# A change to a kernel

A Trainium2 kernel in raw Bass. Each change is traced through the code before it is run; then its result is given, and at the end why.

## The inputs

The reference program's inputs, by name, type and shape:

~~~text
L0_attn_x: float32 [2, 1024, 128]
L0_attn_ln_w: float32 [128]
L0_attn_ln_b: float32 [128]
L0_attn_qkv_w: float32 [384, 128]
L0_attn_qkv_b: float32 [384]
L0_attn_out_w: float32 [128, 128]
L0_attn_out_b: float32 [128]
L0_ffn_gate_w: float32 [128, 64]
L0_ffn_gate_b: float32 [64]
L0_ffn_w1: float32 [64, 128, 512]
L0_ffn_b1: float32 [64, 512]
L0_ffn_w2: float32 [64, 512, 128]
L0_ffn_b2: float32 [64, 128]
L1_attn_W_rvk: float32 [384, 128]
L1_attn_W_out: float32 [128, 128]
L1_attn_time_decay: float32 [128]
L1_attn_time_first: float32 [128]
L1_ffn_Wg: float32 [128, 8]
L1_ffn_W1: float32 [8, 128, 256]
L1_ffn_b1: float32 [8, 256]
L1_ffn_W2: float32 [8, 256, 128]
L1_ffn_b2: float32 [8, 128]
~~~

## The kernel

This version passes the check below. Parts that the changes do not touch are left out, as marked.

~~~python
from contextlib import ExitStack
import concourse.bass as bass
from concourse import mybir
ALU = mybir.AluOpType
ACT = mybir.ActivationFunctionType
AX = mybir.AxisListType.X
F32 = mybir.dt.float32
F16 = mybir.dt.float16
BF16 = mybir.dt.bfloat16
U32 = mybir.dt.uint32
I32 = mybir.dt.int32
P = 128
D = 128
LN_EPS = 1e-5
NORM_EPS = 1e-12
NEG_BIG = -1e38
def build(nc, x_d, ln_w_d, ln_b_d, qkv_w_d, qkv_b_d, out_w_d, out_b_d, gate_w_d, gate_b_d, w1_d, b1_d, w2_d, b2_d,
          rvk_w_d, rout_w_d, decay_d, first_d, wg_d, mw1_d, mb1_d, mw2_d, mb2_d, out_d):
    B, N, _ = x_d.shape
    T = B * N
    NT = T // P
    CH = 4
    NC = NT // CH
    BLK = CH * P
    HEADS, HD = 16, 8
    HG = 4
    NHG = HEADS // HG
    NG = NC * NHG
    KT_TILES = N // P
    VW = 16
    E0, TOPK, CAP, H0 = w1_d.shape[0], 3, 64, w1_d.shape[2]
    SLOTS = E0 * CAP
    NPAIR = E0 // 2
    E1, H1 = mw1_d.shape[0], mw1_d.shape[2]
    HC0 = H0 // P
    HC1 = H1 // P
    SCALE = float(HD) ** 0.5
    RING = 4
# ... lines 39 to 44 stand in the diff
    MOE_END = MOE_FROM + ROUND_TILES * ROUNDS
    def moe_step(n):
        return divmod(n - MOE_FROM, ROUND_TILES) if MOE_FROM <= n < MOE_END else (None, None)
    DOWN = {MOE_FROM + ROUND_TILES * (G + 1) + 2: G for G in range(ROUNDS)}
    def tokens_tile(g):
        n = KT_TILES * g + 1
        return n + 2 if n in DOWN else n + 1 if n - 1 in DOWN else n
    MIX_FROM = {1: 1, 2: 11, 3: 21}
    TOKENS = {tokens_tile(g): g for g in range(1, NG)}
    def tokens_issued(n):
        return sum(1 for at in TOKENS if at < n)
# ... lines 56 to 62 stand in the diff
    xn_rows = nc.dram_tensor("xn_rows", [T, D], F32, kind="Internal").ap()
    slot_out = nc.dram_tensor("slot_out", [SLOTS, D], F32, kind="Internal").ap()
    with ExitStack() as ctx:
        def sb(name, shape, dt=F32):
            return ctx.enter_context(nc.sbuf_tensor(name, shape, dt))
        def sem(name):
            return ctx.enter_context(nc.semaphore(name))
        RA = sb("region_a", [P, 11776])
        RB = sb("region_b", [P, 20480])
        def carve(region, at, words, dt=F32):
            v = region[:, at:at + words]
            return v if dt == F32 else v.bitcast(dt)
        X = carve(RA, 0, 2048).rearrange("p (t d) -> p t d", d=D)
        QKA = carve(RA, 2048, 4096).rearrange("p (s t d) -> p s t d", s=2, d=D)
        KS = carve(RA, 6144, 1024, F16).rearrange("p (n w d) -> p n w d", w=4, d=HD)
        QS = carve(RA, 7168, 1024, F16).rearrange("p (n w d) -> p n w d", w=4, d=HD)
        LG = carve(RA, 8192, 1024).rearrange("p (t e) -> p t e", e=E0)
        TMP = carve(RA, 9216, 1024)
        EQ = carve(RA, 10240, 1536, BF16).rearrange("p (k t e) -> p k t e", k=TOPK, e=E0)
        RANK = carve(RA, 0, 1536, F16).rearrange("p (k t r) -> p k t r", k=TOPK, r=CAP)
        WHO = carve(RA, 6144, 1536, F16).rearrange("p (k t e) -> p k t e", k=TOPK, e=E0)
        RW = 2816
        ring_w1 = [carve(RA, RW * i, 1024).rearrange("p (e n) -> p e n", e=2) for i in range(RING)]
        ring_w2 = [carve(RA, RW * i + 1024, 1024).rearrange("p (e c d) -> p e c d", e=2, d=D) for i in range(RING)]
        b1_rows = carve(RA, 2048, 512)[0:E0].rearrange("e (m c) -> e c m", c=HC0)
        b1_cols = carve(RA, RW * 3 + 2048, HC0 * E0).rearrange("p (c e) -> p c e", e=E0)
        ring_b2 = carve(RA, 0, RW * RING).rearrange("p (i w) -> p i w", i=RING)[:, :, 2560:2688]
        ring_in = [carve(RA, RW * i + 2688, 128) for i in range(RING)]
        MW1 = carve(RA, 0, 2048).rearrange("p (e h) -> p e h", e=E1)
        MW2 = carve(RA, 2048, 2048).rearrange("p (e c d) -> p e c d", e=E1, d=D)
        KT = carve(RB, 0, 4096, F16).rearrange("p (g n) -> p g n", g=NHG)
        QT = carve(RB, 4096, 4096, F16).rearrange("p (g n) -> p g n", g=NHG)
# ... lines 95 to 111 left out
        before = sb("before", [P, P], BF16)
# ... lines 113 to 138 left out
        IXF = sb("top_if", [P, NT, TOPK])
        GE = sb("gates", [P, NT, TOPK])
        GS = sb("gate_sum", [P, NT])
        POS = sb("pos", [P, TOPK, NT])
        VAL = sb("valid", [P, TOPK, NT])
        SLF = sb("slot_f", [P, TOPK, NT])
        SLG = sb("slot_gather", [P, TOPK, NT], U32)
# ... lines 146 to 157 left out
        y_even, y_odd = XN[:].rearrange("p t d -> p (t d)")[:, 0:CH * TOPK * D], sb("y_rows", [P, CH * TOPK * D])[:]
        YGS = [r.rearrange("p (t k d) -> p t k d", k=TOPK, d=D) for r in (y_even, y_odd)]
# ... lines 160 to 166 left out
        XN2 = carve(STG, 0, 512).rearrange("p (t d) -> p t d", d=D)
        XN2T = carve(STG, 512, 2048).rearrange("p (c n) -> p c n", c=NC)
        GTT = XN[:].rearrange("p t d -> p (t d)")[:, CH * TOPK * D:CH * TOPK * D + BLK]
        OTT = KSL[:, 0:BLK]
        G8 = sb("g8", [P, NC, CH, E1])
        L8 = sb("l8", [P, CH, E1])
        P8 = sb("p8", [P, CH, E1])
        M8 = sb("m8", [P, CH, 8])
        I8 = sb("i8", [P, CH, 8], U32)
        I8F = sb("i8f", [P, CH, 2])
        S4 = sb("s4", [P, CH])
        WDEC = sb("w_decay", [P, 1])
        VN = sb("var_n", [P, CH])
        YN = sb("rstd_n", [P, CH])
        TN = sb("step_n", [P, CH])
        PP, AA, BB = (HB[:].rearrange("p i n -> p (i n)")[:, (BLK + 1) * i:(BLK + 1) * (i + 1)] for i in range(3))
        NEGW = sb("neg_w", [P, 1])
        ps = [ctx.enter_context(nc.psum_tensor(f"bank{i}", [P, 512], F32)) if i > 3 else None for i in range(8)]
        S = ctx.enter_context(nc.psum_tensor("scores", [P, HG, 512], F32))
        for i in range(4):
            ps[i] = S[:, i]
        AV = ps[4]
        DECAY, FIRST, LNW, LNB, VB = (COL[:, 16 + i:17 + i] for i in range(5))
        names = """w_in c_in l1_in mw_in y_out const_ready xn_out base_done pool_chain dve_chain
            var_ready std_ready xn_ready hvar_ready hstd_ready hscale_ready hn_ready w1_in wt_ps wt_sb xnt_ps xnt_sb hnt_ps ht_sb qkv_ps qkv_sb v_ps v_sb lg_ps lg_sb
            sq_ready nq_ready ns_ready inv_ready kn_ready qn_ready hi_k hi_q lo_k lo_q kt_ps qt_ps kt_sb qt_sb late_in late_sq late_std late_split late_ps late_sb
            qk_ready exp_done av_done a_evac ep_ps ep_used top_ready gexp_ready mask_ready count_ready slots_ready
            ranked inverted slot_ready b1_in b1_ps b1_sb b2_in bt_ps bt_sb up_done h_sb gelu_done htr_ps htr_sb down_done y_sb
            ot_ps ot_sb x1_ps x1_sb var2_ready std2_ready xn2_ready xn2t_ps xn2t_sb lg2_ps l8_ready p8_exp g_ready
            rvk_ps kx_sb vx_sb er_sb gt_ps gt_sb d_ready d_exp combined first_combined pool_wkv rw_ready decay_exp up2 relu_done down2 acc_done fin_ps fin_sb""".split()
        s = {n: sem(n) for n in names}
        x_in = [sem(f"x_in{c}") for c in range(NC)]
        ring_in_a = [sem(f"ring_a{i}") for i in range(RING)]
        ring_in_b = [sem(f"ring_b{i}") for i in range(RING)]
        ring_in_x = [sem(f"ring_x{i}") for i in range(RING)]
        gathered = [sem(f"gathered{c}") for c in range(NC)]
        out_done = [sem(f"out_done{i}") for i in range(2)]
        def chain(eng, name):
            count = [0]
            def link(ins):
                count[0] += 1
                ins.then_inc(s[name], 1)
                eng.wait_ge(s[name], count[0])
            return link
        block = ctx.enter_context(nc.Block())
        @block.sync
        def _(sp):
            for c in range(NC):
                sp.dma_start(X[:, CH * c:CH * c + CH, :], x_v[:, CH * c:CH * c + CH, :]).then_inc(x_in[c], 16)
            sp.dma_start(WL[:, 3], out_w_d).then_inc(s["w_in"], 16)
            sp.dma_start(qkv_b[:], qkv_b_d.partition_broadcast(P)).then_inc(s["c_in"], 16)
            for h in range(2):
                sp.dma_start(gate_w[:, h], gate_w_d).then_inc(s["c_in"], 16)
            sp.dma_start(gate_b[:], gate_b_d.partition_broadcast(P)).then_inc(s["c_in"], 16)
            sp.dma_start(out_b[:], out_b_d.partition_broadcast(P)).then_inc(s["c_in"], 16)
            for dst, src in ((WL1[:, 0:3], rvk_w_d.rearrange("(j p) d -> p j d", p=P)), (WL1[:, 3], rout_w_d),
                             (SMALL[0:16], mb1_d.rearrange("e (c p) -> (e c) p", p=P)),
                             (SMALL[16:17], decay_d.unsqueeze(0)), (SMALL[17:18], first_d.unsqueeze(0))):
                sp.dma_start(dst, src).then_inc(s["w1_in"], 16)
            sp.wait_ge(s["xn_ready"], NC)
            sp.dma_start(xn_rows.rearrange("(t p) d -> p t d", p=P), XN[:]).then_inc(s["xn_out"], 16)
            sp.dma_start(WG[:], wg_d).then_inc(s["l1_in"], 16)
            sp.dma_start(MB2[:], mb2_d).then_inc(s["l1_in"], 16)
            def load_up(m, i):
                sp.dma_start(ring_w1[i], w1_d[2 * m:2 * m + 2].rearrange("e p h -> p e h")).then_inc(ring_in_a[i], 16)
            def load_down(m, i):
                sp.dma_start(ring_w2[i].rearrange("p e c d -> p e (c d)"),
                             w2_d[2 * m:2 * m + 2].rearrange("e (p c) d -> p e (c d)", c=HC0)).then_inc(ring_in_b[i], 16)
            def load_shifts(G):
                for e in range(2):
                    first = 2 * RING * G + e
# ... lines 238 to 271 left out
        def _(pool):
# ... lines 273 to 292 left out
                pool.wait_ge(s["nq_ready"], c % 2 + 1)
                qk = QKA[:, :, CH * c:CH * c + CH, :].rearrange("p s t d -> p s (t d)")
                g.tensor_tensor(TMPs[c % 2].rearrange("p (s n) -> p s n", s=2), qk, qk, ALU.mult).then_inc(s["late_in"], 1)
            for c in range(EARLY):
                qa = QKA[:, 0, CH * c:CH * c + CH, :].rearrange("p t (h d) -> p (t h) d", d=HD)
                pool.wait_ge(s["inv_ready"], c + 1)
                g.tensor_tensor(qa, qa, NS[:, 0:64].unsqueeze(2).to_broadcast([P, CH * HEADS, HD]), ALU.mult).then_inc(s["qn_ready"], 1)
                if c == EARLY - 1:
                    late_squares(NC - 1)
                pool.wait_ge(s["hi_q"], c + 1)
                qs = QSs[c % 2]
                g.tensor_tensor(qs[:, :, 2:4, :], qa.unsqueeze(2).to_broadcast([P, CH * HEADS, 2, HD]), qs[:, :, 0:2, :],
                                ALU.subtract).then_inc(s["lo_q"], 1)
                if c == 0:
                    late_squares(EARLY)
            pool.wait_ge(s["xn_ready"], NC)
            for c in range(NC):
                rows = slice(CH * c, CH * c + CH)
                g.tensor_tensor(BASE[:, rows, :], X[:, rows, :], XN[:, rows, :], ALU.add).then_inc(s["base_done"], 1)
            for c in range(NC):
                rows = slice(CH * c, CH * c + CH)
                pool.wait_ge(s["base_done"], NC)
                g.tensor_tensor(BASE[:, rows, :], BASE[:, rows, :], out_b[:].unsqueeze(1).to_broadcast([P, CH, D]), ALU.add
                                ).then_inc(s["base_done"], 1)
            pool.wait_ge(s["xn_out"], 16)
            pool.wait_ge(s["slot_ready"], 1)
            pool.wait_ge(s["late_split"], 2 * (NC - EARLY))
            for m in range(NPAIR):
                if m >= RING and m % RING == 0:
                    pool.wait_ge(s["h_sb"], m)
                g.indirect_dma_start(ring_in[m % RING], None, xn_rows, bass.IndirectOffsetOnAxis(IDX[:, m:m + 1], 0),
                                     bounds_check=T - 1, oob_is_err=True).then_inc(ring_in_x[m % RING], 16)
# ... lines 325 to 333 stand in the diff
                pool.wait_ge(gathered[c], 16 * TOPK * CH)
                chunk = slice(CH * c, CH * c + CH)
                n = (TOPK + 1) * (c - 2)
                y = YGS[c % 2]
                g.tensor_tensor(y, y, GE[:, chunk, :].unsqueeze(3).to_broadcast([P, CH, TOPK, D]), ALU.mult
                                ).then_inc(s["combined"], 1)
                for k in range(TOPK):
                    pool.wait_ge(s["combined"], n + k + 1)
                    g.tensor_tensor(BASE[:, chunk, :], BASE[:, chunk, :], y[:, :, k, :], ALU.add).then_inc(s["combined"], 1)
            def mix(c):
                pool.wait_ge(s["d_ready"], 4 * c + 1)
                if c:
                    pool.wait_ge(s["rw_ready"], c)
                g.tensor_tensor(D2, KX, PP[:, 1:BLK + 1], ALU.subtract).then_inc(s["pool_wkv"], 1)
                pool.wait_ge(s["d_ready"], 4 * c + 3)
                g.tensor_tensor(F1, PP[:, 0:BLK], PM, ALU.subtract).then_inc(s["pool_wkv"], 1)
                pool.wait_ge(s["d_exp"], 4 * c + 2)
                pool.wait_ge(s["vx_sb"], c + 1)
                g.tensor_tensor(EV, D2, VX, ALU.mult).then_inc(s["pool_wkv"], 1)
                pool.wait_ge(s["d_exp"], 4 * c + 4)
                g.tensor_tensor(T1, F2, VX, ALU.mult).then_inc(s["pool_wkv"], 1)
            gather(0)
            pool.wait_ge(gathered[0], 16 * TOPK * CH)
            gather(1)
            mix(0)
            pool.wait_ge(s["first_combined"], 1)
            gather(2)
            combine(2)
            mix(1)
            pool.wait_ge(s["first_combined"], 2)
            gather(3)
            combine(3)
            mix(2)
            mix(3)
        @block.scalar
        def _(act):
            a = nc.scalar
            for dst, src in ((WL[:, 0:3], qkv_w_d.rearrange("(j p) d -> p j d", p=P)),
                             (LN_ROWS[0:1], ln_w_d.unsqueeze(0)), (LN_ROWS[1:2], ln_b_d.unsqueeze(0)),
                             (LN_ROWS[2:3], qkv_b_d[2 * D:3 * D].unsqueeze(0))):
                act.dma_start(dst, src).then_inc(s["w_in"], 16)
            def deviations(c):
                act.wait_ge(s["var_ready"], c + 1)
                a.activation(SD[:, CH * c:CH * c + CH], VE[:, CH * c:CH * c + CH], ACT.Sqrt).then_inc(s["std_ready"], 1)
            def deviations2(n, tiles):
                act.wait_ge(s["hvar_ready"], n)
                a.activation(RH[:, tiles], V2[:, tiles], ACT.Sqrt, bias=EPS[:]).then_inc(s["hstd_ready"], 1)
            def normed_rows(c):
                act.wait_ge(s["hscale_ready"], min(c, 2) + 1)
                for t in range(CH * c, CH * c + CH):
                    last = a.activation(HN[:, t, :], X[:, t, :], ACT.Identity, bias=NB[:, t:t + 1], scale=RH[:, t:t + 1])
                last.then_inc(s["hn_ready"], 1)
            def gate_cols(c):
                act.wait_ge(s["xnt_ps"], c + 1)
                if c >= 2:
                    act.wait_ge(s["lg_ps"], c - 1)
                a.activation(XNT[:, c % 2], ps[c % 2][:], ACT.Copy).then_inc(s["xnt_sb"], 1)
            def qkv_cols(c):
# ... lines 392 to 495 left out
            def gate_exps(c):
                act.wait_ge(s["l8_ready"], c + 1)
                a.activation(P8[:], L8[:], ACT.Exp).then_inc(s["p8_exp"], 1)
            def values_in(c):
                act.wait_ge(s["rvk_ps"], 3 * c + 2)
                a.activation(VX, ps[5][:], ACT.Copy).then_inc(s["vx_sb"], 1)
            def receptance(c):
                act.wait_ge(s["rvk_ps"], 3 * c + 3)
                a.activation(ER, ps[6][:], ACT.Exp, scale=-1.0).then_inc(s["er_sb"], 1)
            def gates_cols(c):
                act.wait_ge(s["gt_ps"], c + 1)
                a.activation(GTT[0:E1], ps[5][0:E1], ACT.Copy).then_inc(s["gt_sb"], 1)
            def state_exps(c):
                act.wait_ge(s["d_ready"], 4 * c + 2)
                a.activation(D1, D1, ACT.Exp).then_inc(s["d_exp"], 1)
                act.wait_ge(s["pool_wkv"], 4 * c + 1)
                a.activation(D2, D2, ACT.Exp).then_inc(s["d_exp"], 1)
            def output_exps(c):
                act.wait_ge(s["pool_wkv"], 4 * c + 2)
                a.activation(F1, F1, ACT.Exp).then_inc(s["d_exp"], 1)
                act.wait_ge(s["d_ready"], 4 * c + 4)
                a.activation(F2, F2, ACT.Exp).then_inc(s["d_exp"], 1)
            def relus(c, e):
                for k in range(HC1):
                    n = HC1 * (E1 * c + e) + k
                    act.wait_ge(s["up2"], n + 1)
                    if E1 * c + e >= 2 and k == 0:
                        act.wait_ge(s["down2"], E1 * c + e - 1)
                    a.activation(HS[:, e % 2, k], ps[2 * (e % 2) + k][:], ACT.Relu, bias=COL[:, HC1 * e + k:HC1 * e + k + 1]
                                 ).then_inc(s["relu_done"], 1)
            for n in range(TILES):
                exps(n, DOWN.get(n - 1))
# ... lines 528 to 540 stand in the diff
                if e + 1 < E1 * NC:
                    relus((e + 1) // E1, (e + 1) % E1)
                for y in range(1, NC):
                    x, at = y + 1, e - MIX_FROM[y]
                    if at == 0:
                        keys(y)
                    if at == 1:
                        gate_exps(y)
                        values_in(y)
                    if at == 2:
                        receptance(y)
                    if at == 3:
                        state_exps(y)
                        gates_cols(y)
                        if x < NC:
                            before_norm(x)
                    if at == 4:
                        output_exps(y)
                    if x < NC:
                        if at == 6:
                            sqrt2(x)
                        if at == 8:
                            after_norm(x)
        @block.vector
        def _(dve):
            link = chain(dve, "dve_chain")
            v = nc.vector
            def variances(c):
                dve.wait_ge(x_in[c], 16)
                for t in range(CH * c, CH * c + CH):
                    last = v.bn_stats(ST[:, t, :], X[:, t, :])
                link(last)
# ... lines 573 to 702 left out
            v.tensor_tensor(GE[:], MX[:, :, 0:TOPK], MX[:, :, 0:1].to_broadcast([P, NT, TOPK]), ALU.subtract
                            ).then_inc(s["top_ready"], 1)
            link(v.tensor_copy(IXF[:], IX[:, :, 0:TOPK]))
            for k in range(TOPK):
# ... lines 707 to 721 left out
            link(v.tensor_tensor(GE[:], GE[:], GS[:].unsqueeze(2).to_broadcast([P, NT, TOPK]), ALU.mult))
            def slots():
# ... lines 724 to 726 left out
                for k in range(TOPK):
# ... lines 728 to 737 left out
            def slot_hots():
                dve.wait_ge(s["ranked"], 1)
                for k in range(TOPK):
                    v.tensor_tensor(RANK[:, k], iota_e[:, 0:CAP].unsqueeze(1).to_broadcast([P, NT, CAP]),
                                    POS[:, k, :].unsqueeze(2).to_broadcast([P, NT, CAP]), ALU.is_equal)
                    v.tensor_tensor(WHO[:, k], EQ[:, k], TOK[:].unsqueeze(2).to_broadcast([P, NT, E0]), ALU.mult)
                v.tensor_tensor(GE[:], GE[:], VAL[:].rearrange("p k t -> p t k"), ALU.mult).then_inc(s["slots_ready"], 1)
            def slot_tokens():
                dve.wait_ge(s["inverted"], 1)
                v.tensor_copy(IDX[:], ps[6][:, 0:NPAIR]).then_inc(s["slot_ready"], 1)
            def moe_in(G):
                dve.wait_ge(s["bt_ps"], G + 1)
                if G:
                    dve.wait_ge(s["up_done"], RING * G)
                v.tensor_copy(BT, ps[5][:]).then_inc(s["bt_sb"], 1)
            def shift_cols():
                dve.wait_ge(s["b1_ps"], 1)
                dve.wait_ge(s["slots_ready"], 1)
                v.tensor_copy(b1_cols, ps[5][:, 0:HC0 * E0].rearrange("p (c e) -> p c e", e=E0)).then_inc(s["b1_sb"], 1)
                dve.wait_ge(s["b1_sb"], 1)
            def moe_h(G, i):
                dve.wait_ge(s["up_done"], RING * G + i + 1)
                if G:
                    dve.wait_ge(s["htr_ps"], RING * (G - 1) + i + 1)
                v.tensor_copy(HB[:, i], ps[5 + i % 2][:]).then_inc(s["h_sb"], 1)
            def moe_cols(G, i):
                dve.wait_ge(s["htr_ps"], RING * G + i + 1)
                if i == 0 and G:
                    dve.wait_ge(s["down_done"], G)
                first = 2 * (RING * G + i)
                v.tensor_tensor(HTS[:, i].rearrange("p (c e n) -> p c e n", c=HC0, n=CAP), ps[5 + i % 2][:].rearrange("p (c e n) -> p c e n", c=HC0, n=CAP),
                                b1_cols[:, :, first:first + 2].unsqueeze(3).to_broadcast([P, HC0, 2, CAP]), ALU.add).then_inc(s["htr_sb"], 1)
            def moe_y(G):
                dve.wait_ge(s["down_done"], G + 1)
                if G:
                    dve.wait_ge(s["y_out"], 16 * G)
                dve.wait_ge(s["b2_in"], 32 * (G + 1))
                v.tensor_tensor(Y, ps[7][:].rearrange("p (i d) -> p i d", d=D), ring_b2, ALU.add).then_inc(s["y_sb"], 1)
            def combine(c):
                dve.wait_ge(gathered[c], 16 * TOPK * CH)
                if c:
                    dve.wait_ge(s["first_combined"], c)
                for k in range(TOPK):
                    for t in range(CH * c, CH * c + CH):
                        last = v.scalar_tensor_tensor(BASE[:, t, :], YGS[c % 2][:, t - CH * c, k, :], GE[:, t, k:k + 1], BASE[:, t, :], ALU.mult, ALU.add)
                    if k < TOPK - 1:
                        link(last)
                last.then_inc(s["first_combined"], 1)
                dve.wait_ge(s["first_combined"], c + 1)
            def x1_norm(c):
                chunk = slice(CH * c, CH * c + CH)
                dve.wait_ge(s["x1_ps"], c + 1)
                if c >= 2:
                    dve.wait_ge(s["combined"], (TOPK + 1) * (c - 1))
                xs = BASE[:, chunk, :]
                v.tensor_tensor(xs, xs, ps[5][:].rearrange("p (t d) -> p t d", d=D), ALU.add).then_inc(s["x1_sb"], 1)
                dve.wait_ge(s["x1_sb"], c + 1)
                for t in range(CH):
                    last = v.bn_stats(ST[:, t, :], BASE[:, CH * c + t, :])
                link(last)
                for t in range(CH):
                    last = v.bn_aggr(MV[:, t, :], ST[:, t, :])
                link(last)
                if c >= 2:
                    v.tensor_scalar(MV[:, 0:CH, 1], MV[:, 0:CH, 1], LN_EPS, None, ALU.add).then_inc(s["var2_ready"], 1)
            def inverse_root():
                link(v.tensor_scalar(VN[:], MV[:, 0:CH, 1], LN_EPS, None, ALU.add))
                link(v.tensor_scalar(YN[:].bitcast(U32), VN[:].bitcast(U32), 1, None, ALU.logical_shift_right))
                link(v.tensor_scalar(YN[:].bitcast(I32), YN[:].bitcast(I32), -1.0, 1597463007.0, ALU.mult, ALU.add))
                for i in range(3):
                    link(v.scalar_tensor_tensor(TN[:], YN[:], -0.5, YN[:], ALU.mult, ALU.mult))
                    link(v.tensor_tensor(TN[:], TN[:], VN[:], ALU.mult))
                    link(v.scalar_tensor_tensor(YN[:] if i < 2 else RS[:, 0:CH], TN[:], 1.5, YN[:], ALU.add, ALU.mult))
            def x1_scale(c):
                if c >= 2:
                    dve.wait_ge(s["std2_ready"], c - 1)
                    link(v.reciprocal(RS[:, 0:CH], SD[:, 0:CH]))
                else:
                    inverse_root()
                if c:
                    dve.wait_ge(s["xn2t_ps"], c)
                for t in range(CH):
                    last = v.tensor_scalar(XN2[:, t, :], BASE[:, CH * c + t, :], MV[:, t, 0:1], RS[:, t:t + 1], ALU.subtract, ALU.mult)
                last.then_inc(s["xn2_ready"], 1)
            def attention_rows(c):
                dve.wait_ge(s["ot_ps"], c + 1)
                if c:
                    dve.wait_ge(s["x1_ps"], c)
                v.tensor_scalar(OTT, ps[6][:], VB, None, ALU.add).then_inc(s["ot_sb"], 1)
            def normed_cols(c):
                dve.wait_ge(s["xn2t_ps"], c + 1)
                v.tensor_copy(XN2T[:, c], ps[6][:]).then_inc(s["xn2t_sb"], 1)
# ... lines 830 to 832 left out
            def values_in(c):
                dve.wait_ge(s["rvk_ps"], 3 * c + 2)
                v.tensor_copy(VX, ps[5][:]).then_inc(s["vx_sb"], 1)
# ... lines 836 to 886 left out
            def time_mix_out(c):
                now = slice(0, BLK)
                dve.wait_ge(s["d_exp"], 4 * c + 4)
                v.tensor_tensor(NU, F1, AA[:, now], ALU.mult)
                link(v.tensor_tensor(DE, F1, BB[:, now], ALU.mult))
                link(v.tensor_tensor(DE, DE, F2, ALU.add))
                dve.wait_ge(s["pool_wkv"], 4 * c + 4)
                v.tensor_tensor(NU, NU, T1, ALU.add)
                dve.wait_ge(s["er_sb"], c + 1)
                link(v.scalar_tensor_tensor(DE, ER, 1.0, DE, ALU.add, ALU.mult))
            def time_mix_end(c):
                link(v.reciprocal(DE, DE))
                if c >= 2:
                    dve.wait_ge(s["fin_ps"], c - 1)
                v.tensor_tensor(RWT[c % 2], NU, DE, ALU.mult).then_inc(s["rw_ready"], 1)
# ... lines 902 to 910 left out
            def mixed(c):
                dve.wait_ge(s["fin_ps"], c + 1)
                xs = BASE[:, CH * c:CH * c + CH, :]
                v.tensor_tensor(xs, xs, ps[6][:].rearrange("p (t d) -> p t d", d=D), ALU.add).then_inc(s["fin_sb"], 1)
                dve.wait_ge(s["fin_sb"], c + 1)
# ... lines 916 to 918 left out
            for n in range(TILES):
# ... lines 920 to 932 left out
                    slot_hots()
                if n == 18:
                    late_cols(0, 2)
                    late_split(3, 1)
                    late_split(3, 0)
                if n == 22:
                    slot_tokens()
                if n == 25:
                    late_cols(1, 2)
                if n == 27:
                    late_cols(2, 3)
                if n == 29:
                    late_cols(3, 3)
                    dve.wait_ge(s["late_sb"], 4)
                if n == 30:
                    shift_cols()
                if n == 31:
                    moe_in(0)
                if n - 1 in DOWN:
                    moe_y(DOWN[n - 1])
                if step == 0:
                    moe_h(G, 0)
                if step == 1:
                    for i in (1, 2, 3):
                        moe_h(G, i)
                if step == 3:
                    moe_cols(G, 0)
                if step == 4:
                    moe_cols(G, 1)
                    moe_cols(G, 2)
                if step == 5:
# ... lines 964 to 1012 stand in the diff
                        gates_in(y)
                    if at == 1:
                        gates(y)
                    if at == 2:
                        time_mix(y)
                    if at == 3:
                        time_mix_first(y)
                    if at == 4:
                        time_mix_states(y)
                    if x < NC:
                        if at == 5:
                            x1_norm(x)
                        if at == 7:
                            x1_scale(x)
                    if at == (6 if x < NC else 5):
                        time_mix_out(y)
                    if at == (8 if x < NC else 6):
                        time_mix_end(y)
                    if at == 9:
                        mixed(y)
        @block.tensor
        def _(pe):
            mm, tr = nc.tensor.matmul, nc.tensor.transpose
            def turn(src, c, bank, ready, done, freed):
                pe.wait_ge(s[ready], c + 1)
                if c >= 2:
                    pe.wait_ge(s[freed], c - 1)
                for j in range(CH):
                    last = tr(ps[bank][:, P * j:P * j + P], src[:, CH * c + j, :], ident[:])
                last.then_inc(s[done], 1)
            def turn_xn(c):
# ... lines 1044 to 1226 left out
            def invert():
                pe.wait_ge(s["slots_ready"], 1)
                pe.wait_ge(s["late_sb"], 1)
                for k in range(TOPK):
                    for t in range(NT):
                        for odd in range(2):
                            last = mm(ps[6][CAP * odd:CAP * odd + CAP, 0:NPAIR], RANK[:, k, t, :], WHO[:, k, t, odd:E0:2],
                                      start=(k == 0 and t == 0), stop=(k == TOPK - 1 and t == NT - 1), skip_group_check=True)
# ... lines 1235 to 1241 left out
            def attention_cols(c):
                pe.wait_ge(s["ep_used"], NHG * (c + 1))
                if c:
                    pe.wait_ge(s["er_sb"], c)
                for t in range(CH):
                    last = tr(ps[6][:, P * t:P * t + P], OH[:, c, t].rearrange("p g w -> p (g w)"), ident[:])
                last.then_inc(s["ot_ps"], 1)
            def attention_out(c):
                pe.wait_ge(s["ot_sb"], c + 1)
                if c:
                    pe.wait_ge(s["gt_sb"], c)
                for t in range(CH):
                    last = mm(ps[5][:, P * t:P * t + P], OTT[:, P * t:P * t + P], WT[:, 3, :], start=True, stop=True)
                last.then_inc(s["x1_ps"], 1)
            def normed(c):
                pe.wait_ge(s["xn2_ready"], c + 1)
                if c == 1:
                    pe.wait_ge(s["fin_sb"], 1)
                for t in range(CH):
                    last = tr(ps[6][:, P * t:P * t + P], XN2[:, t, :], ident[:])
                last.then_inc(s["xn2t_ps"], 1)
            def rvk(c, j, bank):
                mm(ps[bank][:], WT[:, j, :], XN2T[:, c, :], start=True, stop=True).then_inc(s["rvk_ps"], 1)
            def keys_logits(c):
                pe.wait_ge(s["xn2t_sb"], c + 1)
                if c:
                    pe.wait_ge(s["fin_sb"], c)
                rvk(c, 6, 6)
                for t in range(CH):
                    last = mm(ps[5][:, E1 * t:E1 * t + E1], XN2T[:, c, P * t:P * t + P], WG[:], start=True, stop=True)
                last.then_inc(s["lg2_ps"], 1)
            def values_in(c):
                pe.wait_ge(s["l8_ready"], c + 1)
                rvk(c, 5, 5)
            def receptance(c):
                pe.wait_ge(s["kx_sb"], c + 1)
                rvk(c, 4, 6)
            def gates_out(c):
                pe.wait_ge(s["g_ready"], c + 1)
                pe.wait_ge(s["vx_sb"], c + 1)
                for t in range(CH):
                    last = tr(ps[5][0:E1, P * t:P * t + P], G8[:, c, t, :], ident[:])
                last.then_inc(s["gt_ps"], 1)
# ... lines 1285 to 1323 left out
                    hidden(G, 0)
                if step == 4:
                    hidden(G, 1)
                    hidden(G, 2)
                if step == 5:
                    hidden(G, 3)
                    if G + 1 < ROUNDS:
                        slots_in(G + 1)
            pe.wait_ge(s["kt_sb"], EARLY)
            pe.wait_ge(s["qt_sb"], 1)
            pe.wait_ge(s["lg_sb"], NC)
            scores(0, 0, first=True)
            scores(0, 1, first=True)
            scores(1, 0)
            pe.wait_ge(s["l1_in"], 32)
            for n in range(TILES):
                if n == MOE_FROM:
                    pe.wait_ge(s["late_sb"], 2 * (NC - EARLY))
                if n + 2 == NHG * KT_TILES:
                    pe.wait_ge(s["qt_sb"], EARLY)
                tile(n)
                if n == 0:
                    next_queries()
                if n == 9:
                    counts()
                if n == 17:
                    late_turn(0)
                if n == 22:
                    invert()
                if n in (25, 27, 29):
                    late_turn((n - 23) // 2)
                if n == 30:
# ... lines 1356 to 1381 stand in the diff
                for k in range(HC1):
                    n = HC1 * (E1 * c + e) + k
                    if n >= 4:
                        pe.wait_ge(s["relu_done"], n - 3)
                    mm(ps[2 * (e % 2) + k][:], MW1[:, e, P * k:P * k + P], XN2T[:, c, :], start=True, stop=True).then_inc(s["up2"], 1)
            def down2(c, e):
                n = E1 * c + e
                pe.wait_ge(s["relu_done"], HC1 * (n + 1))
                if n >= 2:
                    pe.wait_ge(s["acc_done"], n - 1)
                for t in range(CH):
                    for k in range(HC1):
                        last = mm(ps[4 + 3 * (e % 2)][:, D * t:D * t + D], HS[:, e % 2, k, P * t:P * t + P], MW2[:, e, k, :],
                                  start=(k == 0), stop=(k == HC1 - 1))
                last.then_inc(s["down2"], 1)
            pe.wait_ge(s["mw_in"], 32)
            up2(0, 0)
            tokens_out(NG)
            for e in range(E1 * NC):
                if e + 1 < E1 * NC:
                    up2((e + 1) // E1, (e + 1) % E1)
# ... lines 1403 to 1410 stand in the diff
                        keys_logits(y)
                    if at == 1:
                        values_in(y)
                    if at == 2:
                        receptance(y)
                    if at == 3:
                        gates_out(y)
                        if x < NC:
                            attention_cols(x)
                    if x < NC:
                        if at == 4:
                            attention_out(x)
                        if at == 8:
                            normed(x)
                    if at == 9:
                        finish(y)
_INS = ["L0_attn_x", "L0_attn_ln_w", "L0_attn_ln_b", "L0_attn_qkv_w", "L0_attn_qkv_b", "L0_attn_out_w", "L0_attn_out_b",
        "L0_ffn_gate_w", "L0_ffn_gate_b", "L0_ffn_w1", "L0_ffn_b1", "L0_ffn_w2", "L0_ffn_b2", "L1_attn_W_rvk", "L1_attn_W_out",
        "L1_attn_time_decay", "L1_attn_time_first", "L1_ffn_Wg", "L1_ffn_W1", "L1_ffn_b1", "L1_ffn_W2", "L1_ffn_b2"]
def kernel(**inputs):
    import numpy as np
    import concourse.bacc as bacc
    from concourse.bass_utils import run_bass_kernel_spmd
    nc = bacc.Bacc("TRN2", target_bir_lowering=False, num_devices=1)
    arrays, args = {}, []
    for name in _INS:
        a = np.ascontiguousarray(inputs[name])
        arrays[f"in_{name}"] = a
        args.append(nc.dram_tensor(f"in_{name}", a.shape, mybir.dt.from_np(a.dtype), kind="ExternalInput").ap())
    args.append(nc.dram_tensor("out_0", inputs["L0_attn_x"].shape, F32, kind="ExternalOutput").ap())
    build(nc, *args)
    return run_bass_kernel_spmd(nc, [arrays], core_ids=[0]).results[0]["out_0"]
~~~

## The check

Each version is built for the chip and then run in the instruction-level simulator with its race detector on. The run must end, and the outputs must be finite and agree with the reference within bounds. A version can fail by a data race, a semaphore race, a deadlock, NaN or inf, wrong values, a read of memory that it has not written, or a refusal by the build. The simulator fills memory that was never written with NaN and refuses most reads of bytes that still belong to an earlier tile.

## Change 1, to the kernel above

~~~diff
--- before.py
+++ after.py
@@ -39,6 +39,7 @@
     ROUNDS = NPAIR // RING
     EARLY = N // BLK
     PBUF = 4
+    WINDOW = 4
     TILES = KT_TILES * NG
     ROUND_TILES = 6
     MOE_FROM = 4 * KT_TILES
@@ -56,7 +57,7 @@
     def downs_issued(n):
         return sum(1 for at in DOWN if at + 1 < n)
     LATE = (9, 17, 22, 25, 27, 29, 30)
-    MIXED = (94, 109, 111, 112, 120, 125)
+    MIXED = (89, 104, 106, 107, 115, 120)
     PAIRED = LATE + MIXED + tuple(range(MOE_FROM, MOE_END)) + (MOE_END + 2, MOE_END + 3)
     x_v = x_d.rearrange("b n d -> (b n) d").rearrange("(t p) d -> p t d", p=P)
     out_v = out_d.rearrange("b n d -> (b n) d").rearrange("(t p) d -> p t d", p=P)
@@ -325,9 +326,10 @@
             pool.wait_ge(s["y_out"], 16 * ROUNDS)
             def gather(c):
                 for t in range(CH * c, CH * c + CH):
-                    if t > CH * c:
-                        pool.wait_ge(gathered[c], 16 * TOPK * (t - CH * c))
                     for k in range(TOPK):
+                        n = TOPK * (t - CH * c) + k
+                        if n >= WINDOW:
+                            pool.wait_ge(gathered[c], 16 * (n - WINDOW + 1))
                         g.indirect_dma_start(YGS[c % 2][:, t - CH * c, k, :], None, slot_out, bass.IndirectOffsetOnAxis(SLG[:, k, t:t + 1], 0),
                                              bounds_check=SLOTS - 1, oob_is_err=True).then_inc(gathered[c], 16)
             def combine(c):
@@ -528,13 +530,13 @@
                 if n == 6:
                     act.wait_ge(s["top_ready"], 1)
                     a.activation(GE[:], GE[:], ACT.Exp).then_inc(s["gexp_ready"], 1)
+                if n == 108:
+                    gate_exps(0)
+                if n == 109:
+                    receptance(0)
+                if n == 110:
+                    state_exps(0)
                 if n == 113:
-                    gate_exps(0)
-                if n == 114:
-                    receptance(0)
-                if n == 115:
-                    state_exps(0)
-                if n == 118:
                     output_exps(0)
             relus(0, 0)
             for e in range(E1 * NC):
@@ -964,49 +966,49 @@
                     moe_cols(G, 3)
                     if G + 1 < ROUNDS:
                         moe_in(G + 1)
+                if n == 88:
+                    attention_rows(0)
                 if n == 93:
-                    attention_rows(0)
-                if n == 98:
                     combine(0)
-                if n == 100:
+                if n == 95:
                     x1_norm(0)
+                if n == 97:
+                    x1_scale(0)
                 if n == 102:
-                    x1_scale(0)
-                if n == 107:
                     normed_cols(0)
-                if n == 110:
+                if n == 105:
                     gates_in(0)
                     keys(0)
                     time_mix(0)
-                if n == 112:
+                if n == 107:
                     values_in(0)
-                if n == 113:
+                if n == 108:
                     gates(0)
-                if n == 114:
+                if n == 109:
                     time_mix_first(0)
-                if n == 116:
+                if n == 111:
                     gates_cols(0)
                     time_mix_states(0)
+                if n == 112:
+                    attention_rows(1)
+                if n == 113:
+                    time_mix_out(0)
+                if n == 116:
+                    combine(1)
                 if n == 117:
-                    attention_rows(1)
-                if n == 118:
-                    time_mix_out(0)
-                if n == 121:
-                    combine(1)
+                    time_mix_end(0)
+                if n == 119:
+                    x1_norm(1)
+                if n == 120:
+                    x1_scale(1)
                 if n == 122:
-                    time_mix_end(0)
-                if n == 124:
-                    x1_norm(1)
+                    mixed(0)
                 if n == 125:
-                    x1_scale(1)
-                if n == 127:
-                    mixed(0)
+                    normed_cols(1)
             evacuate(NG - 1)
             divide(NG - 1)
             for e in range(E1 * NC):
                 accumulate(e // E1, e % E1)
-                if e == 0:
-                    normed_cols(1)
                 for y in range(1, NC):
                     x, at = y + 1, e - MIX_FROM[y]
                     if at == 0:
@@ -1356,26 +1358,28 @@
                     shifts()
                 if n == 31:
                     slots_in(0)
-                if n == 92:
+                if n == 87:
                     attention_cols(0)
-                if n == 94:
+                if n == 89:
                     attention_out(0)
+                if n == 101:
+                    normed(0)
+                if n == 104:
+                    keys_logits(0)
                 if n == 106:
-                    normed(0)
-                if n == 109:
-                    keys_logits(0)
+                    values_in(0)
+                if n == 107:
+                    receptance(0)
+                if n == 110:
+                    gates_out(0)
                 if n == 111:
-                    values_in(0)
-                if n == 112:
-                    receptance(0)
+                    attention_cols(1)
                 if n == 115:
-                    gates_out(0)
-                if n == 116:
-                    attention_cols(1)
+                    attention_out(1)
                 if n == 120:
-                    attention_out(1)
-                if n == 125:
                     finish(0)
+                if n == 124:
+                    normed(1)
             for half in range(2):
                 values(TILES - 1, half)
             def up2(c, e):
@@ -1403,8 +1407,6 @@
                 if e == 1:
                     pe.wait_ge(s["ep_used"], NG)
                 down2(e // E1, e % E1)
-                if e == 0:
-                    normed(1)
                 for y in range(1, NC):
                     x, at = y + 1, e - MIX_FROM[y]
                     if at == 0:
~~~

### Trace

1. Hunks in order.
 - `WINDOW = 4` is added, a Python constant.
 - `MIXED` moves each entry down by 5; it feeds `PAIRED`.
 - `gather`: the wait on `gathered[c]` moves from once per tile `t` to once per DMA from `n = 4` on, with value `16 * (n - WINDOW + 1)`. It touches `YGS`, `SLG`, `slot_out` and `gathered[c]`.
 - Scalar: `gate_exps(0)`, `receptance(0)`, `state_exps(0)` and `output_exps(0)` move to tiles 108, 109, 110 and 113.
 - Vector: the chunk-0 and chunk-1 steps move by 5 tiles, and `normed_cols(1)` moves from after `accumulate(0, 0)` to tile 125. Banks 5 and 6 are touched.
 - Tensor: the same shift by 5, and `normed(1)` moves from the expert loop to tile 124, on bank 6.

2. Sizes needed for tracing. X has 2048 words, so NT = 16, T = 2048 and NC = 4. `LG` has 1024 words = 16 * E0, so E0 = 64, NPAIR = 32 and ROUNDS = 8. The tile numbers fit N = 1024: KT_TILES = 8, EARLY = 2, NG = 16, TILES = 128. Then MOE_FROM = 32, MOE_END = 80, and the last key of DOWN is 32 + 48 + 2 = 82, so `moe_y(7)` sits at tile 83.

3. Does the earlier start collide with the expert rounds on banks 5 and 6? The first moved step is `attention_cols(0)` at 87, after the last round's step at 79 and after `moe_y(7)` at 83. The rounds' `moe_h` and `moe_cols` reads of banks 5 and 6 precede `attention_rows(0)` on the vector queue, but the tensor write itself needs a wait. `attention_cols(0)` shows only `ep_used`. The last `hidden` is `hidden(7, 3)`, and the final down matmul at about tile 82 needs `htr_sb` from `moe_cols(7, 3)`; the body of that matmul is left out. The old tile 92 had the same printed predecessors in the same queue, all of them before 87 as well, so the shift removes none of them.

4. Is there a wait cycle in the chunk-0 chain? `ot_ps` 1 (PE 87) feeds vector 88; `ot_sb` feeds PE 89; `x1_norm(0)` runs at 95 and `x1_scale(0)` at 97; PE 101 transposes; vector 102 copies; PE 104 multiplies. Then `gates_in` and `keys` come at 105, `values_in` at PE 106, `receptance` at PE 107, scalar 108 to 110, `gates_out` at PE 110 and `gates_cols` at vector 111. Each producer keeps the lead in tiles it had before. `combine(0)` at vector 93 waits for `gathered[0]` = 16*3*4 = 192, which depends on `y_out` = 128 after `moe_y(7)` at 83, already earlier on that queue. No cycle appears in the printed part.

5. Chunk 1: `attention_cols(1)` at PE 111 waits `er_sb` 1 from scalar 109. `attention_out(1)` at PE 115 waits `ot_sb` 2 (vector 112) and `gt_sb` 1 (vector 111). `x1_norm(1)` at 119 waits `x1_ps` 2. `x1_scale(1)` at 120 waits `xn2t_ps` 1, so XN2 is not overwritten under the first transpose.

6. Does `normed(1)` at 124 overwrite bank 6 too early? `finish(0)` at PE 120 fills bank 6, `mixed(0)` at vector 122 reads it and increments `fin_sb`. `normed` has `if c == 1: pe.wait_ge(s["fin_sb"], 1)` and also waits `xn2_ready` 2. Both increments are issued by the vector queue at 122 and 120, before `normed_cols(1)` at 125 waits `xn2t_ps` 2. The copy lands in `XN2T[:, 1]`, a column block of its own. Next on bank 6 is `keys_logits(1)` at e = 1, with `pe.wait_ge(s["xn2t_sb"], c + 1)` = 2. That closes the move.

7. `MIXED` and `tokens_tile`: g = 11 gives tile 89, now a tile of `MIXED`. The users of `PAIRED` are left out. Tiles such as 33 and 41 already carry tokens while in `PAIRED` through `range(MOE_FROM, MOE_END)`, so the coincidence is of a kind that already occurs.

8. `gather`, by hand, with c = 0. Before: t = 0 issues 3 DMAs; the next trip waits 48, the sum of everything issued; then 96 after 6 and 144 after 9. Each wait asked for all increments issued so far, so only one set of increments could satisfy it.

9. After: n = 0 to 3 are issued with no wait, each adding 16 to `gathered[0]`, up to 64. At n = 4 the wait is 16 * (4 - 4 + 1) = 16 with four DMAs outstanding. At n = 7 it is 64 with seven issued (112 possible). At n = 11 it is 128 with eleven issued (176 possible).

10. Can different increments meet the wait for 16? The Trainium skill's DMA page says each of the 16 engines posts its own +1 as it finishes, and that with two DMAs in flight on one semaphore a wait can pass before the earlier has landed, because the later one's early completions fill the count. It prescribes one semaphore per in-flight slot. Here four gathers share one semaphore, so 16 can be, for example, ten increments from DMA 0 and six from DMA 1.

11. Does being on one Pool queue order them? The page on DMA states that two DMAs through the same engine are not ordered in completion, and nothing orders the 16 engines. No line adds an order between gathers of the window.

12. Is data damaged? Each DMA writes its own `YGS[c % 2][:, t - CH * c, k, :]`, and consumers wait for 192, the full total. `gather(2)` follows `first_combined` 1, `gather(3)` follows 2. So values hold; the partial waits serve only as throttling. The count also never exceeds what is issued, so no hang. The check still counts a wait that different increments can meet as a failure.

13. Do other printed DMA semaphores tolerate partial waits? `x_in[c]`, `ring_in_a[i]` and `ring_in_x[i]` are per chunk or per slot, and `y_out` is waited between rounds; none printed shows the windowed pattern. The new wait stands alone.

14. Weighing: the retimed schedule closes on `fin_sb`, `xn2_ready` and `xn2t_sb`. The windowed `gathered[c]` wait is ambiguous on every schedule from n = 4 of the first gather. The forecast is a semaphore race there; the doubt is whether the detector treats queue order of Pool DMAs as ordering their increments.

Verdict before the run: it fails with a semaphore race (chance of passing: 20 in 100).

### Result

The version failed with a semaphore race.

~~~text
SemaphoreRace: Pool (I-392) waits for semaphore $225 gathered0 >= 16, which can be met by Pool (I-380) (incremented it to 16) and also by Pool (I-389) (incremented it to 64): on hardware the wait may pass after either.
~~~

## Trying a fix

Steps 9 and 10 found it: I-380 is the first gather on `gathered0`, I-389 the fourth, and I-392 the wait for 16 at `n = 4`. A repair can give each of the `WINDOW` slots its own semaphore, so each partial count belongs to finished gathers, and the window still slides.

~~~diff
--- before.py
+++ after.py
@@ -201,5 +201,8 @@
         ring_in_b = [sem(f"ring_b{i}") for i in range(RING)]
         ring_in_x = [sem(f"ring_x{i}") for i in range(RING)]
-        gathered = [sem(f"gathered{c}") for c in range(NC)]
+        gathered = [sem(f"gathered{i}") for i in range(WINDOW)]
+        def rows_gathered(eng, c):
+            for i in range(WINDOW):
+                eng.wait_ge(gathered[i], 16 * (CH * TOPK // WINDOW) * (c + 1))
         out_done = [sem(f"out_done{i}") for i in range(2)]
         def chain(eng, name):
@@ -328,11 +331,11 @@
                 for t in range(CH * c, CH * c + CH):
                     for k in range(TOPK):
-                        n = TOPK * (t - CH * c) + k
+                        n = TOPK * t + k
                         if n >= WINDOW:
-                            pool.wait_ge(gathered[c], 16 * (n - WINDOW + 1))
+                            pool.wait_ge(gathered[n % WINDOW], 16 * (n // WINDOW))
                         g.indirect_dma_start(YGS[c % 2][:, t - CH * c, k, :], None, slot_out, bass.IndirectOffsetOnAxis(SLG[:, k, t:t + 1], 0),
-                                             bounds_check=SLOTS - 1, oob_is_err=True).then_inc(gathered[c], 16)
+                                             bounds_check=SLOTS - 1, oob_is_err=True).then_inc(gathered[n % WINDOW], 16)
             def combine(c):
-                pool.wait_ge(gathered[c], 16 * TOPK * CH)
+                rows_gathered(pool, c)
                 chunk = slice(CH * c, CH * c + CH)
                 n = (TOPK + 1) * (c - 2)
@@ -356,5 +359,5 @@
                 g.tensor_tensor(T1, F2, VX, ALU.mult).then_inc(s["pool_wkv"], 1)
             gather(0)
-            pool.wait_ge(gathered[0], 16 * TOPK * CH)
+            rows_gathered(pool, 0)
             gather(1)
             mix(0)
@@ -777,5 +780,5 @@
                 v.tensor_tensor(Y, ps[7][:].rearrange("p (i d) -> p i d", d=D), ring_b2, ALU.add).then_inc(s["y_sb"], 1)
             def combine(c):
-                dve.wait_ge(gathered[c], 16 * TOPK * CH)
+                rows_gathered(dve, c)
                 if c:
                     dve.wait_ge(s["first_combined"], c)
~~~

Gather `n` is issued only after its slot holds 16 * (n // 4), so one gather per semaphore is in flight. A chunk adds 48 to each slot; consumers wait for 48 * (c + 1) on all four, and later increments follow the counted ones through Pool's wait. The semaphore total stays at four and the largest count is 192. The risks are a left-out use of `gathered` and a fault in the shifted schedule that this one hid; neither seems likely. Chance of passing: 80 in 100.

The patched version passed the check.

The pass fits this: each partial wait can now be met by only one set of increments, those of its slot's earlier gathers. The patched version was not run on a chip. It cures the fault with the sliding window kept. `rows_gathered(pool, 0)` still drains the window between `gather(0)` and `gather(1)`, as the wait for 192 in its place did before the patch. `CH * TOPK // WINDOW` is exact only where the window divides 12, which nothing asserts. The shifted tiles passed only together with the patch.

## Why change 1 failed

The rule for DMA increments such as these is that those which a wait does not count must be ordered after the wait or after the increments it counts. Before the change each wait took everything issued so far, and that protected these lines. The reason on the chip is on the DMA page named in step 10.

On values only the checker objects: consumers waited for the full 192, and each gather wrote its own `YGS` slice. The window was only looser than meant: at n = 11, 128 of 176 can arrive with all eleven unfinished. Whether that overfills the Pool descriptor carveout was not run.

The trace in hindsight. The forecast was right, and steps 8 to 10 decided it. Step 7 is false in "33 and 41 already carry tokens": 40 is a key of `DOWN`, so `tokens_tile(5)` gives 42; 33 is right, and 42 also lies in the expert range, so its conclusion holds. Step 3's down matmul, step 6's `finish` and step 13's survey rest partly on left-out lines. The result settles the closing doubt: Pool queue order did not count as ordering the increments. The patched version keeps the retimed tiles and passes, so they held no second fault that the check finds.

To carry over. When a wait for all outstanding DMAs becomes a sliding window on one shared semaphore, compare each wait value with the total that may already be issued. If it is smaller, and the increments it does not count are not ordered after those it counts, give each in-flight slot its own semaphore.
